# A change to a kernel

A Trainium2 kernel in raw Bass. Each change is traced through the code before it is run; then its result is given, and at the end why.

## The inputs

From the reference program:

~~~python
kernel_name = 'mk_xattn_ffn_d2_seqx_r4_f62e88'
~~~

The reference program's inputs, by name, type and shape:

~~~text
x: float32 [4, 1024, 256]
ctx_768: float32 [4, 64, 192]
mask_BxS2_bk0: bool [4, 64]
L0_xattn_W_q: float32 [256, 512]
L0_xattn_W_k: float32 [192, 512]
L0_xattn_W_v: float32 [192, 512]
L0_xattn_W_o: float32 [512, 256]
L0_xattn_b_o: float32 [256]
L0_ffn_Wr: float32 [256, 8]
L0_ffn_W1: float32 [8, 256, 1024]
L0_ffn_W2: float32 [8, 1024, 256]
L1_xattn_w_q: float32 [256, 1024]
L1_xattn_w_k: float32 [192, 1024]
L1_xattn_w_v: float32 [192, 1024]
L1_xattn_w_o: float32 [1024, 256]
L1_xattn_b_o: float32 [256]
L1_ffn_Wg: float32 [256, 8]
L1_ffn_W11: float32 [8, 256, 512]
L1_ffn_W12: float32 [8, 256, 512]
L1_ffn_W2: float32 [8, 512, 256]
~~~

## The kernel

This version passes the check below. Parts that the changes do not touch are left out, as marked.

~~~python
from contextlib import ExitStack
import numpy as np
import concourse.bass as bass
import concourse.mybir as mybir
from concourse.alu_op_type import AluOpType as ALU
F32 = mybir.dt.float32
F32R = mybir.dt.float32r
BF16 = mybir.dt.bfloat16
I32 = mybir.dt.int32
U8 = mybir.dt.uint8
ACT = mybir.ActivationFunctionType
AX = mybir.AxisListType
P = 128
B, SEQ, D = 4, 1024, 256
TOK = B * SEQ
NT = TOK // P
KC = D // P
KEYS, CTX, DH = 64, 192, 64
CP = CTX // 2
E = 8
EPS = 1e-5
BIG = -3.3895313892515355e38
G = 4
# ... lines 24 to 34 left out
def is_int(v):
    return isinstance(v, (int, np.integer))
# ... lines 37 to 41 left out
        self.eng, self.sem, self.base, self.n, self.j = eng, sem, round_ * n, n, 0
# ... lines 43 to 49 left out
    def __init__(self, eng, sem, start, steps, need=wait):
        self.eng, self.sem, self.start, self.steps, self.need, self.j = eng, sem, start, list(steps), need, 0
# ... lines 52 to 69 left out
    def need(eng, sem, value):
        if not is_int(value) or value > 0:
            eng.wait_ge(sem, base.get(sem, 0) + value)
    return need
class Program:
    def __init__(self, nc):
        self.nc = nc
        self.keep = ExitStack()
        self.shared = {}
    def sb(self, name, shape, dt=F32):
        return self.keep.enter_context(self.nc.sbuf_tensor(name, shape, dt))
    def at(self, kib, name, shape, dt=F32):
        size = int(np.prod(shape[1:])) * mybir.dt.size(dt)
        assert int(kib * 1024) % 32 == 0 and kib * 1024 + size <= ARENA * 1024, (name, kib, size)
        return self.nc.alloc_sbuf_tensor_at(name, shape, dt, offset=self.arena + int(kib * 1024))
    def sem(self, name):
        return self.nc.alloc_semaphore(name=name)
    def both(self, name):
        if name not in self.shared:
            self.shared[name] = self.sem(name)
        return self.shared[name]
ARENA = 172
HALF = 1 / 16
def constants(p, ins):
    p.arena = p.nc.sbuf_base + -p.nc.sbuf_base % 512
    pad = p.arena - (p.nc.sbuf_base + -p.nc.sbuf_base % 32)
    p.keep.enter_context(p.nc.sbuf_tensor("arena", [P, ARENA * 256 + pad // 4], F32))
# ... lines 97 to 110 left out
    p.factor0 = p.sb("factor0", [P, NT])
# ... lines 112 to 117 left out
    p.s_zero, p.s_zeroed = p.sem("zero_memset"), p.sem("zero_fill")
    p.s_const, p.s_sel, p.s_vec, p.s_head = (p.sem(n) for n in ("const_memset", "const_select", "const_vector", "first_head"))
    st = Stage()
    def loads(e):
        for q in range(4):
            t = slice(q * NT // 4, (q + 1) * NT // 4)
            e.dma_start(p.x[:, t, 0:D], ins["x"].rearrange("(t p) d -> p t d", p=P)[:, t, :]).then_inc(p.s_x[q], 16)
        e.wait_ge(p.s_zero, 1)
        for q in range(E):
            e.dma_start(p.d0[q * CAP:(q + 1) * CAP, :].rearrange("(p r) d -> p (r d)", p=P),
                        p.zero[:, :]).then_inc(p.s_zeroed, 16)
            r0, n = E * CAP + q * SEQ // 2, SEQ // 2
            e.dma_start(p.d0[r0:r0 + n, :].rearrange("(p r) d -> p (r d)", p=P),
                        p.zero[:, 0:n // P * D]).then_inc(p.s_zeroed, 16)
        e.dma_start(p.d1[IDLE_ROW:IDLE_ROW + T1, :].rearrange("(p r) d -> p (r d)", p=P),
                    p.zero[:, 0:T1 // P * DW]).then_inc(p.s_zeroed, 16)
        e.dma_start(p.out[TOK:TOK + T1, :].rearrange("(p r) d -> p (r d)", p=P),
                    p.zero[:, 0:T1 // P * D]).then_inc(p.s_zeroed, 16)
    def gpsimd(e):
# ... lines 137 to 144 left out
        e.iota(p.iota_i[:, :], pattern=[[P, NT]], base=0, channel_multiplier=1).then_inc(p.s_sel, 1)
    def vector(e):
        e.memset(p.zero[:, :], 0.0).then_inc(p.s_zero, 1)
# ... lines 148 to 152 left out
        e.tensor_copy(p.first_head[:, 0:KEYS], p.ones_b[0:1, 0:KEYS]).then_inc(p.s_head, 1)
        e.tensor_scalar(p.first_head[:, KEYS:P], p.ones_b[0:1, KEYS:P], 0.0, None, ALU.mult).then_inc(p.s_head, 1)
    st.loads, st.gpsimd, st.vector = loads, gpsimd, vector
    return st
ZEROED = 16 * (2 * E + 2)
VECTOR = 2 * E + 1
def attention_setup(p, layer, ins, base, before):
    H = 8 if layer == 0 else 16
    PR, W, INNER = H // 2, H * KEYS, H * DH
    NB = W // 512
    n = f"L{layer}_"
    at = lambda kib, name, *shape: p.at(kib, n + name, *shape)
    if layer == 0:
        m_hi, m_lo = (at(k, x, [P, B, KC, W], F32R) for k, x in ((0, "m_hi"), (16, "m_lo")))
        n_hi, n_lo = (at(k, x, [P, B, PR, D], F32R) for k, x in ((32, "n_hi"), (48, "n_lo")))
        masked = at(64, "masked", [1, B, W], BF16)
# ... lines 169 to 175 stand in the diff
        keep_u = at(135, "keep_u", [P, B * KEYS], U8)
# ... lines 177 to 217 stand in the diff
            for h in range(2):
                e.wait_ge(before.s_st[h], 16 * E)
# ... lines 220 to 257 stand in the diff
            need(e, s_wo, 16)
# ... lines 259 to 265 stand in the diff
            mm = e.matmul(o, vd[:, r, b, :], wo[:, r, :], start=True, stop=(r > 0))
            if r == 0:
# ... lines 268 to 277 stand in the diff
            e.activation(n_hi[:, b, r, :], n_ps(b * PR + r), ACT.Copy).then_inc(s_nhi, 1)
    def vector(e):
        for j in range(E):
            e.memset(p.next[:, :, j:j + 1], float(j * (CAP if layer == 0 else ROOM))).then_inc(s_next, 1)
        if layer == 0:
# ... lines 283 to 302 stand in the diff
                                keep[0:1, b, :, :].to_broadcast([1, H, KEYS]),
                                -BIG, BIG, ALU.mult, ALU.add).then_inc(s_masked, 1)
    def vector_bias(e):
        need(e, s_bo, 16)
# ... lines 307 to 318 stand in the diff
            need(e, s_nhi, b * PR + r + 1)
# ... lines 320 to 334 stand in the diff
    ps = p.psum
    m_hi, m_lo, n_hi, n_lo, masked, wr = setup.m_hi, setup.m_lo, setup.n_hi, setup.n_lo, setup.masked, p.wr[layer]
    H = 8 if layer == 0 else 16
    CH = 1 if layer == 0 else 2
    RA = 5 if layer == 0 else 12
    NR = 18 if layer == 0 else 24
    PR, W = H // 2, H * KEYS
    NB = W // 512
    TC = T1 // P
    n = f"L{layer}_"
    GROUPS = [(a, a + G) for a in range(0, NT - G, G)] + [(NT - 4, NT - 2), (NT - 2, NT)]
    FIRST, LAST = -8, NT + 5
    LAG = 10 if layer == 0 else 9
    RING = 12
    at = lambda kib, name, shape, dt=F32: p.at(kib, n + name, shape, dt)
# ... lines 350 to 375 left out
    ranks = small("ranks", [P, G + 1, E])
    f1, r1, r2, r3, r4 = (small(x, [P, G, 1]) for x in ("f1", "r1", "r2", "r3", "r4"))
    if layer == 0:
        stage = at(82.25, "stage", [P, RING, D])
        own_row = small("own_row", [P, NT, 1])
    else:
        row1 = small("row1", [P, NT, CH], I32)
        rowf = small("rowf", [P, G, CH])
# ... lines 384 to 388 left out
        num_i = small("num_i", [P, NT1], I32)
        base_row = small("base", [P, 1, E])
        first = small("first", [P, NT1, 1])
        ra, rb = (small(x, [P, NT1, 1]) for x in ("ra", "rb"))
        tail_i = small("tail_i", [P, E], I32)
        assert place["next"] <= 160
# ... lines 395 to 401 stand in the diff
    s_bn1, s_ag1, s_bn2, s_ag2 = S("stats1"), S("mean_var1"), S("stats2"), S("mean_var2")
    s_eps, s_rs, s_nb2 = S("var_eps"), S("rstd"), S("neg_mean2")
    s_xn, s_xT, s_xThi, s_xTlo = S("xn"), S("xT"), S("xT_hi"), S("xT_lo")
    s_sim, s_mx, s_exp, s_rcp, s_p = (S(x) for x in ("scores", "max", "exp", "reciprocal", "prob"))
    s_pT, s_pThi, s_pTlo, s_out, s_res = (S(x) for x in ("pT", "pT_hi", "pT_lo", "output", "residual"))
    s_xf, s_xfT, s_xfTc, s_lgp, s_lg = (S(x) for x in ("xf", "xfT", "xfT_copied", "logits", "logits_copied"))
    s_route, s_rexp, s_pos, s_posr = (S(x) for x in ("routing", "route_exp", "ranks", "ranks_copied"))
    s_scat, s_store = [S(f"scattered{j}") for j in range(RING)], [S(f"x_stored{j}") for j in range(4)]
    s_const = S("own_rows")
    S_BANK, T_BANK, O_BANK, X_BANK = 0, 4, 6, 7
    RANK0 = 256
    LOGITS = slice(RANK0 + (G + 1) * E, RANK0 + (G + 2) * E)
    ok = lambda t: 0 <= t < NT
    flat = lambda ap: ap.rearrange("p a b -> p (a b)")
    iters = range(FIRST, LAST)
    def scores_ps(t):
        return flat(ps[:, S_BANK + (t % 2) * NB:S_BANK + (t % 2 + 1) * NB, :])
    def pT_ps():
        return flat(ps[:, T_BANK:T_BANK + NB, :])
# ... lines 421 to 441 left out
    def sync(e):
        if layer == 1:
            out_t = p.out[0:TOK, :].rearrange("(t p) d -> p t d", p=P)
            for t in range(NT):
                need(e, s_res, t + 1)
                e.dma_start(out_t[:, t, :], p.x[:, t, 0:D]).then_inc(s_store[t % 4], 16)
# ... lines 448 to 461 left out
    def tensor(e):
        e.wait_ge(p.s_sel, 3)
        for t in iters:
# ... lines 465 to 475 left out
            if ok(t):
                need(e, s_p, t + 1)
                need(e, s_pTlo, t)
                for r in range(PR):
                    mm = e.transpose(ps[:, T_BANK + r // 4, (r % 4) * P:(r % 4 + 1) * P],
# ... lines 481 to 485 left out
            if ok(t + 4):
                need(e, s_xn, t + 5)
                for c in range(KC):
                    mm = e.transpose(ps[:, X_BANK, c * P:(c + 1) * P], xn[:, t % 2, c * P:(c + 1) * P],
                                     p.ident[:, :])
                mm.then_inc(s_xT, 1)
            if ok(t - 2):
                need(e, s_xf, t - 1)
                for c in range(KC):
                    mm = e.transpose(ps[:, X_BANK, 256 + c * P:256 + (c + 1) * P],
                                     rows2(t - 2)[:, c * P:(c + 1) * P], p.ident[:, :])
                mm.then_inc(s_xfT, 1)
            if ok(t + 3):
# ... lines 499 to 501 left out
                for q in range(NB):
# ... lines 503 to 505 left out
                    for c in range(KC):
                        for j, (a, m) in enumerate(((xT_hi, m_hi), (xT_lo, m_hi), (xT_hi, m_lo))):
                            mm = e.matmul(bank, a[:, (t + 3) % 2, c, :], m[:, b, c, q * 512:(q + 1) * 512],
# ... lines 509 to 515 left out
            if ok(t):
# ... lines 517 to 519 left out
                for r in range(PR):
                    for j, (a, m) in enumerate(((pT_hi, n_hi), (pT_lo, n_hi), (pT_hi, n_lo))):
                        mm = e.matmul(o, a[:, r, :], m[:, b, r, :], start=(r == 0 and j == 0),
                                      stop=(r == PR - 1 and j == 2))
                mm.then_inc(s_out, 1)
            if ok(t - 2):
                need(e, s_xfTc, t - 1)
                for c in range(KC):
                    mm = e.matmul(ps[:, O_BANK, LOGITS], xfT[:, c, :], wr[:, c, :], start=(c == 0), stop=(c == KC - 1))
                mm.then_inc(s_lgp, 1)
            g = rank_at(t)
            if g is not None:
                N = GROUPS[g][1] - GROUPS[g][0]
# ... lines 533 to 537 left out
                for j in range(N):
                    mm = e.matmul(ps[:, O_BANK, RANK0 + N * E:RANK0 + (N + 1) * E], p.ones_b[:, :], oh_b[:, j, :],
                                  start=(j == 0), stop=(j == N - 1))
                mm.then_inc(s_pos, 1)
    def scalar(e):
        for t in iters:
            if ok(t + 8) and t < -4:
                setup.scalar_m(e, t + 8)
            if -4 <= t < 0:
                setup.scalar_n(e, t + 4)
            if ok(t):
                need(e, s_pT, t + 1)
                e.activation(flat(pT_hi[:, :, :]), pT_ps(), ACT.Copy).then_inc(s_pThi, 1)
            if ok(t + 4):
                need(e, s_xT, t + 5)
                need(e, s_xfT, cnt(t - 2))
                e.activation(flat(xT_hi[:, t % 2, :, :]), ps[:, X_BANK, 0:D], ACT.Copy).then_inc(s_xThi, 1)
            if ok(t - 2):
                need(e, s_xfT, t - 1)
                e.activation(flat(xfT[:, :, :]), ps[:, X_BANK, 256:512], ACT.Copy).then_inc(s_xfTc, 1)
            for g, (a, b) in enumerate(GROUPS):
                if t == rank_iter(g):
                    need(e, s_route, g * NR + 2)
                    e.activation(ex[:, 0:b - a, :], sh[:, 0:b - a, :], ACT.Exp).then_inc(s_rexp, 1)
            if ok(t + 2):
                q = t % 2
                need(e, s_mx, t + 3)
                need(e, s_pT, cnt(t))
                for h in range(H):
                    last = e.activation(prob[q][:, h * KEYS:(h + 1) * KEYS], scores_ps(t)[:, h * KEYS:(h + 1) * KEYS],
                                        ACT.Exp, bias=nmx[:, q, h, :], accum_out=sm[:, q, h, :])
                last.then_inc(s_exp, 1)
            if ok(t - 1):
                i = t % 4
                need(e, s_nb2, t)
                if layer == 0:
                    need(e, s_scat[(t - 1) % RING], 16 * ((t - 1) // RING))
                else:
                    need(e, s_store[(t - 1) % 4], 16 * ((t - 1) // 4 + 1))
                e.activation(rows2(t - 1), p.x[:, t - 1, 0:D], ACT.Identity, bias=nb2[:, i:i + 1],
                             scale=rs[:, i, 0:1]).then_inc(s_xf, 1)
    def gpsimd(e):
        def scatter(u):
            need(e, s_route, routed(u))
            need(e, s_xf, u + 1)
            for c in range(CH):
                dst = p.d0 if layer == 0 else p.d1
                idx = p.row0[:, u:u + 1] if layer == 0 else row1[:, u, c:c + 1]
                src = rows2(u) if layer == 0 else p.x[:, u, :]
                e.indirect_dma_start(dst[:, :], bass.IndirectOffsetOnAxis(ap=idx, axis=0),
                                     src, None).then_inc(s_scat[u % RING], 16)
        if layer == 1:
            for h in range(2):
                e.wait_ge(before.s_st[h], 16 * E)
        for t in iters:
            if ok(t + 1):
                q = (t + 1) % 2
                need(e, s_rcp, t + 2)
                pr = prob[q][:, :].rearrange("p (h k) -> p h k", h=H)
                e.tensor_tensor(pr, pr, rc[:, q, :, :].to_broadcast([P, H, KEYS]), ALU.mult).then_inc(s_p, 1)
            if layer == 1 and t == 1:
                setup.need(e, setup.s_n, setup.NS)
# ... lines 600 to 609 stand in the diff
            if t < NT - 1:
                for u in scattered_at(t):
                    scatter(u)
            if ok(t - 1) or ok(t + 6):
                lo, hi = pair(t)
                i = t % 4
# ... lines 616 to 620 left out
                if ok(t - 1):
                    need(e, s_rs, nrs(t))
                    e.tensor_scalar(nb2[:, i:i + 1], mv[:, i, 0, 0:1], -1.0, rs[:, i, 0:1],
                                    ALU.mult, ALU.mult).then_inc(s_nb2, 1)
            if t >= NT - 1:
                for u in scattered_at(t):
                    scatter(u)
    def routing(e, g):
        a, b = GROUPS[g]
        N = b - a
# ... lines 631 to 683 left out
        else:
            both = [P, N, CH, E]
# ... lines 686 to 727 left out
    def vector(e):
# ... lines 729 to 737 left out
        for t in iters:
# ... lines 739 to 742 left out
            if t == 1 and layer == 1:
                e.memset(zero[:, :], 0.0).then_inc(s_zero, 1)
# ... lines 745 to 756 left out
            if g is not None:
                N = GROUPS[g][1] - GROUPS[g][0]
                e.tensor_copy(flat(ranks[:, 0:N + 1, :]), ps[:, O_BANK, RANK0:RANK0 + (N + 1) * E]).then_inc(s_posr, 1)
            if ok(t - 3):
                g = [a <= t - 3 < b for a, b in GROUPS].index(True)
                a, b = GROUPS[g]
                e.tensor_copy(lg[:, (g % 2) * G + t - 3 - a, :], ps[:, O_BANK, LOGITS]).then_inc(s_lg, 1)
                if t - 3 == b - 1:
                    todo.append((g, routing(e, g)))
                    todo[-1][1].add_wait(s_lg, b)
            def more(k):
                k = 2 * NR if t >= NT else k
                while todo and k > 0:
                    g, s = todo[0]
                    before = s.j
                    s.more(k, (s_rexp, s_posr) if t < rank_iter(g) else (s_posr,) if t == rank_iter(g) else ())
                    k -= s.j - before
# ... lines 774 to 776 left out
            if ok(t + 2):
                need(e, s_sim, t + 3)
# ... lines 779 to 783 left out
            if ok(t):
                need(e, s_pThi, t + 1)
                e.tensor_tensor(flat(pT_lo[:, :, :]), pT_ps(), flat(pT_hi[:, :, :]).bitcast(F32),
                                ALU.subtract).then_inc(s_pTlo, 1)
            if ok(t - 1):
                need(e, s_bn2, t)
                e.bn_aggr(mv[:, t % 4, 0, :], stats[:, t % 2, 0, :]).then_inc(s_ag2, 1)
# ... lines 791 to 797 stand in the diff
                e.wait_ge(p.s_x[(t + 6) // (NT // 4)], 16)
            if ok(t + 6):
                need(e, s_cmb, t + 7 if layer == 1 else 0)
                e.bn_stats(stats[:, t % 2, 1, :], x6).then_inc(s_bn1, 1)
            more(1)
# ... lines 803 to 806 left out
            if ok(t + 4):
                need(e, s_xThi, t + 5)
                need(e, s_xfTc, cnt(t - 2))
                e.tensor_tensor(flat(xT_lo[:, t % 2, :, :]), ps[:, X_BANK, 0:D],
                                flat(xT_hi[:, t % 2, :, :]).bitcast(F32), ALU.subtract).then_inc(s_xTlo, 1)
            more(2)
            if ok(t + 5):
# ... lines 814 to 816 left out
                e.tensor_scalar(xn[:, (t + 1) % 2, :], p.x[:, t + 5, 0:D], mv[:, i, 1, 0:1], rs[:, i, 1:2],
                                ALU.subtract, ALU.mult).then_inc(s_xn, 1)
            more(2)
        assert not todo
        if layer == 1:
            plan(e)
# ... lines 823 to 829 stand in the diff
                               s_pT, s_pThi, s_pTlo, s_out, s_res, s_xf, s_xfT, s_xfTc, s_lgp, s_lg)}
    st.done |= {s: nrs(LAST) for s in (s_eps, s_rs)}
    st.done |= {s: len(GROUPS) for s in (s_rexp, s_pos, s_posr)}
    st.done |= {s_scat[r]: 16 * CH * len(range(r, NT, RING)) for r in range(RING)}
    st.done |= {s_route: NR * len(GROUPS), s_const: 1}
    return st
def experts_capacity(p, ins, setup, rows_from):
    ps = p.psum
# ... lines 838 to 840 left out
    at = lambda kib, name, shape, dt=F32: p.at(kib, n + name, shape, dt)
    pair = lambda name, k0, k1, shape: [at(k, f"{name}{j}", shape, F32R) for j, k in enumerate((k0, k1))]
    w1, w2 = at(98, "w1", [P, KC, F0]), at(106, "w2", [P, F0 // P, D])
    w1_hi, w1_lo = pair("w1_hi", 114, 0, [P, KC, F0]), pair("w1_lo", 122, 8, [P, KC, F0])
    w2_hi, w2_lo = pair("w2_hi", 130, 80.5, [P, FC, D]), pair("w2_lo", 138, 88.5, [P, FC, D])
    h_hi, h_lo = (at(k, x, [P, 2, FC, 3 * P], F32R) for k, x in ((16 + HALF, "h_hi"), (40 + HALF, "h_lo")))
    raw = at(64.5, "raw", [P, 2, KC * F1])
# ... lines 848 to 851 left out
    S = lambda name: p.sem(n + name)
    s_w1, s_w2, s_x = S("w1_loaded"), S("w2_loaded"), S("x_loaded")
    s_w1hi, s_w1lo, s_w2hi, s_w2lo, s_used = S("w1_hi"), S("w1_lo"), S("w2_hi"), S("w2_lo"), S("weights_used")
    s_xT, s_xThi, s_xTlo, s_up = S("xT"), S("xT_hi"), S("xT_lo"), S("up")
    s_hhi, s_hlo, s_dn, s_y, s_st = S("h_hi"), S("h_lo"), S("down"), S("y_copied"), [S("y_stored0"), S("y_stored1")]
# ... lines 857 to 861 left out
    UP_BANK, Y_BANK = 0, 6
    X_BANK = 0
# ... lines 864 to 880 left out
    def load_raw(q, e, j):
        wait(q, s_rlo, 2 * e + j - 1)
        q.dma_start(raw[:, j, :].rearrange("p (c f) -> p c f", c=KC),
                    ins[("w11", "w12")[j]][e, :, :].rearrange("(c p) f -> p c f", p=P)).then_inc(s_raw[j], 16)
    def store_raw(q, e, j):
        q.wait_ge(s_rhi, 2 * e + j + 1)
# ... lines 887 to 893 stand in the diff
        rows_from.need(q, rows_from.s_out, NT)
        for j in range(2):
# ... lines 896 to 901 stand in the diff
            if e + 1 < E:
                load_x(q, e + 1)
            else:
                late(q)
            store_raw(q, e, 0)
            if e + 2 < E:
                load_w1(q, e + 2)
            if e + 1 < E:
                load_raw(q, e + 1, 0)
            store_raw(q, e, 1)
            if e + 2 < E:
                load_w2(q, e + 2)
            if e + 1 < E:
                load_raw(q, e + 1, 1)
            for h, (c0, cn) in enumerate(HALVES):
                q.wait_ge(s_y, TC * e + c0 + cn)
                q.dma_start(rows[:, e, c0:c0 + cn, :], y[:, h, 0:cn, :]).then_inc(s_st[h], 16)
    def transposes(q, e):
        q.wait_ge(s_x, 16 * (e + 1))
        wait(q, s_hlo, 2 * FC * e)
        for c in range(TC):
            for kc in range(KC):
                mm = q.transpose(ps[:, X_BANK + c, kc * P:(kc + 1) * P],
                                 xin[:, c, kc * P:(kc + 1) * P], p.ident[:, :])
            mm.then_inc(s_xT, 1)
    def tensor(q):
        transposes(q, 0)
        def up(e, par, h):
            c0, cn = HALVES[h]
            q.wait_ge(s_xTlo, TC * e + TC)
            if h == 0:
                q.wait_ge(s_w1lo, e + 1)
            for m in range(FC):
                i = (2 * e + h) * FC + m
                wait(q, s_hlo, i - 3)
                bank = ps[:, UP_BANK + m % 4, 0:cn * P]
                k = 0
                for c in range(KC):
                    for a, x in ((w1_hi, xT_hi), (w1_hi, xT_lo), (w1_lo, xT_hi)):
                        mm = q.matmul(bank, a[par][:, c, m * P:(m + 1) * P], x[:, c, c0 * P:(c0 + cn) * P],
                                      start=(k == 0), stop=(k == 3 * KC - 1))
                        k += 1
                mm.then_inc(s_up, 1)
        def down(e, par, h):
            c0, cn = HALVES[h]
            if h == 0:
                q.wait_ge(s_w2lo, e + 1)
            q.wait_ge(s_hlo, (2 * e + h + 1) * FC)
            for c in range(cn):
                i = TC * e + c0 + c
                wait(q, s_y, i - 1)
                bank = ps[:, Y_BANK + (c0 + c + par) % 2, 0:D]
                k = 0
                for m in range(FC):
                    for a, w in ((h_hi, w2_hi), (h_lo, w2_hi), (h_hi, w2_lo)):
                        mm = q.matmul(bank, a[:, h, m, c * P:(c + 1) * P], w[par][:, m, :],
                                      start=(k == 0), stop=(k == 3 * FC - 1))
                        k += 1
                mm.then_inc(s_dn, 1)
        def body(e, par, last=False):
            up(e, par, 0)
            up(e, par, 1)
            down(e, par, 0)
            if not last:
# ... lines 966 to 975 stand in the diff
            q.activation(w2_hi[par][:, :, :], w2[:, :, :], ACT.Copy).then_inc(s_w2hi, 1)
        def split_x(e):
            for c in range(TC):
                q.wait_ge(s_xT, TC * e + c + 1)
                if c == 0:
                    wait(q, s_up, 2 * FC * e)
                q.activation(xT_hi[:, :, c * P:(c + 1) * P],
                             ps[:, X_BANK + c, 0:D].rearrange("p (k t) -> p k t", k=KC),
                             ACT.Copy).then_inc(s_xThi, 1)
        def hidden(e, h, last):
            cn = HALVES[h][1]
            for m in range(FC):
                q.wait_ge(s_up, (2 * e + h) * FC + m + 1)
# ... lines 989 to 991 left out
                if m == 3 and (h == 0 or last):
                    split_raw(e, h)
        def split_raw(e, j):
            q.wait_ge(s_raw[j], 16 * (e + 1))
            wait(q, s_rlo, 2 * e + j)
# ... lines 997 to 1004 stand in the diff
            if not last:
                split_w1(e + 1, 1 - par)
                split_w2(e + 1, 1 - par)
                split_raw(e, 1)
                split_x(e + 1)
        pairs(q, lambda e, par: body(e, par, is_int(e) and e == E - 1))
    def vector(q):
        def split_w(e, par):
            q.wait_ge(s_w1hi, e + 1)
            q.tensor_tensor(w1_lo[par][:, :, :], w1[:, :, :], w1_hi[par][:, :, :].bitcast(F32),
                            ALU.subtract).then_inc(s_w1lo, 1)
        def split_x(e):
            for c in range(TC):
                q.wait_ge(s_xThi, TC * e + c + 1)
                q.tensor_tensor(xT_lo[:, :, c * P:(c + 1) * P],
                                ps[:, X_BANK + c, 0:D].rearrange("p (k t) -> p k t", k=KC),
                                xT_hi[:, :, c * P:(c + 1) * P].bitcast(F32), ALU.subtract).then_inc(s_xTlo, 1)
        def hidden(e, h):
            cn = HALVES[h][1]
            for m in range(FC):
                q.wait_ge(s_hhi, (2 * e + h) * FC + m + 1)
                q.scalar_tensor_tensor(h_lo[:, h, m, 0:cn * P], ps[:, UP_BANK + m % 4, 0:cn * P], 0.0,
                                       h_hi[:, h, m, 0:cn * P].bitcast(F32), ALU.max,
                                       ALU.subtract).then_inc(s_hlo, 1)
        def outputs(e, par, h):
            c0, cn = HALVES[h]
            wait(q, s_st[h], 16 * e)
            for c in range(cn):
# ... lines 1033 to 1035 left out
                q.tensor_copy(y[:, h, c, :], ps[:, Y_BANK + (c0 + c + par) % 2, 0:D]).then_inc(s_y, 1)
# ... lines 1037 to 1048 left out
    def gpsimd(q):
        def split_w(e, par):
            q.wait_ge(s_w2hi, e + 1)
            q.tensor_tensor(w2_lo[par][:, :, :], w2[:, :, :], w2_hi[par][:, :, :].bitcast(F32),
                            ALU.subtract).then_inc(s_w2lo, 1)
# ... lines 1054 to 1065 left out
    st = Stage()
    st.sync, st.tensor, st.scalar, st.gpsimd, st.vector = sync, tensor, scalar, gpsimd, vector
    st.s_w1lo, st.s_w2lo, st.s_up, st.s_y, st.s_st = s_w1lo, s_w2lo, s_up, s_y, s_st
    st.s_rlo, st.s_sthi, st.s_stlo = s_rlo, s_sthi, s_stlo
    st.UPS, st.YS = 2 * FC, TC * E
    return st
def experts_top2(p, ins, rows_from):
    ps = p.psum
# ... lines 1074 to 1076 left out
    at = lambda kib, name, shape, dt=F32: p.at(kib, n + name, shape, dt)
# ... lines 1078 to 1087 left out
    S = lambda name: p.sem(n + name)
    s_w, s_w2, s_x = ([S(f"{x}_loaded{j}") for j in range(2)] for x in ("w1", "w2", "x"))
    s_xT, s_xThi, s_xTlo, s_w2hi, s_w2lo = S("xT"), S("xT_hi"), S("xT_lo"), S("w2_hi"), S("w2_lo")
    s_up, s_sg, s_hf, s_hhi, s_hlo, s_dn, s_y = (S(x) for x in ("up", "silu", "h", "h_hi", "h_lo", "down", "y_scaled"))
    s_mt, s_add = S("meta_steps"), S("rows_added")
    UP_BANK, X_BANK, Y_BANK = 0, 4, 6
# ... lines 1094 to 1109 left out
    def sync(q):
        def expert(i):
            return q.value_load(p.tab[0:1, 1, i:i + 1] if is_int(i) else p.tab[0:1, 1, bass.ds(i, 1)], min_val=0, max_val=E - 1)
        def changed(i):
            return q.value_load(p.tab[0:1, 2, i:i + 1] if is_int(i) else p.tab[0:1, 2, bass.ds(i, 1)], min_val=0, max_val=1)
        def load_up(i, par):
            e = expert(i)
            new = None if is_int(i) and i < 2 else changed(i)
            wait(q, s_up, FC * (i - 1))
            land(q, i)
            q.dma_start(up_w[:, par, :, :, :, :].rearrange("p j w c f -> p (j w c f)").bitcast(F32),
                        up_d[e, :, :], cond=new).then_inc(s_w[par], 16)
        def load_w2(i, par):
            e = expert(i)
            new = None if is_int(i) and i < 2 else changed(i)
            wait(q, s_w2lo, i - 1)
            land(q, i)
            q.dma_start(w2[:, par, :, :], w2_d[:, e, :, :], cond=new).then_inc(s_w2[par], 16)
        def load_x(i, par):
            r = q.value_load(p.tab[0:1, 0, i:i + 1] if is_int(i) else p.tab[0:1, 0, bass.ds(i, 1)], min_val=0, max_val=IDLE_ROW)
            wait(q, s_mt, NM * (i - 1))
            wait(q, s_xT, i - 1)
            land(q, i)
            q.dma_start(xin[:, par, :, :],
                        d1[bass.ds(r, T1), :].rearrange("(c p) d -> p c d", p=P)).then_inc(s_x[par], 16)
        q.wait_ge(rows_from.s_tab, 2)
        rows_from.need(q, rows_from.s_sim, NT)
        load_up(0, 0)
        load_w2(0, 0)
        rows_from.rows_landed(q)
        load_x(0, 0)
        def body(i, par, last):
            if not last:
                load_up(i + 1, 1 - par)
                load_x(i + 1, 1 - par)
                load_w2(i + 1, 1 - par)
        tiles_loop(q, body)
    def tensor(q):
        def transposes(i, par):
            q.wait_ge(s_x[par], 16 * nth(i))
            wait(q, s_xTlo, i)
            for c in range(TC):
                for kc in range(KC):
                    mm = q.transpose(ps[:, X_BANK + kc, c * P:(c + 1) * P],
                                     xin[:, par, c, kc * P:(kc + 1) * P], p.ident[:, :])
            mm.then_inc(s_xT, 1)
        def down(i, par):
            wait(q, s_w2lo, i + 1)
            wait(q, s_hlo, (i + 1) * FC)
            for c in range(TC):
                wait(q, s_y, TC * i + c - 1)
                k = 0
                for m in range(FC):
                    for a, w in ((h_hi, w2_hi), (h_lo, w2_hi), (h_hi, w2_lo)):
                        mm = q.matmul(ps[:, Y_BANK + c, 0:D], a[:, par, m, c * P:(c + 1) * P], w[:, par, m, :],
# ... lines 1165 to 1167 left out
        def body(i, par, last):
            q.wait_ge(s_xTlo, i + 1)
            q.wait_ge(s_w[par], 16 * nth(i))
            for m in range(FC):
                wait(q, s_hf, i * FC + m - 3)
                for half in range(2):
                    bank = ps[:, UP_BANK + m, half * T1:(half + 1) * T1]
                    k = 0
                    for c in range(KC):
                        for w, x in ((0, xT_hi), (0, xT_lo), (1, xT_hi)):
                            mm = q.matmul(bank, up_w[:, par, half, w, c, m * P:(m + 1) * P], x[:, c, :],
# ... lines 1179 to 1191 left out
    def scalar(q):
        def split_w2(i, par):
            q.wait_ge(s_w2[par], 16 * nth(i))
            wait(q, s_dn, TC * (i - 1))
            q.activation(w2_hi[:, par, :, :], w2[:, par, :, :], ACT.Copy).then_inc(s_w2hi, 1)
        def split_x(i, par):
            q.wait_ge(s_xT, i + 1)
            q.activation(xT_hi[:, :, :], ps[:, X_BANK:X_BANK + KC, 0:T1], ACT.Copy).then_inc(s_xThi, 1)
        def hidden_hi(i, par, m):
            q.wait_ge(s_hf, i * FC + m + 1)
            if m == 0:
                wait(q, s_dn, TC * (i - 1))
            q.activation(h_hi[:, par, m, :], hf[:, m, :], ACT.Copy).then_inc(s_hhi, 1)
        def body(i, par, last):
            for m in range(FC):
                q.wait_ge(s_up, i * FC + m + 1)
                wait(q, s_hf, (i - 1) * FC + m + 1)
                q.activation(sg[:, m, :], ps[:, UP_BANK + m, 0:T1], ACT.Silu).then_inc(s_sg, 1)
                if m == 0:
                    split_w2(i, par)
                if 0 < m < 3:
                    hidden_hi(i, par, m - 1)
            if not last:
                split_x(i + 1, 1 - par)
            for m in (2, 3):
                hidden_hi(i, par, m)
        split_x(0, 0)
        tiles_loop(q, body)
    def vector(q):
# ... lines 1221 to 1224 left out
        def split_w2(i, par):
            q.wait_ge(s_w2hi, i + 1)
            q.tensor_tensor(w2_lo[:, par, :, :], w2[:, par, :, :], w2_hi[:, par, :, :].bitcast(F32),
                            ALU.subtract).then_inc(s_w2lo, 1)
# ... lines 1229 to 1244 left out
        def outputs(i, par):
            for c in range(TC):
                wait(q, s_dn, TC * i + c + 1)
                wait(q, s_mt, NM * (i + 1))
                q.tensor_scalar(y[:, par, c, :], ps[:, Y_BANK + c, 0:D], wt[:, par, c, :], None,
                                ALU.mult).then_inc(s_y, 1)
        def body(i, par, last):
            small = meta(i, par)
            for m in range(FC):
                q.wait_ge(s_sg, i * FC + m + 1)
                wait(q, s_hlo, (i - 1) * FC + m + 1)
                q.tensor_tensor(hf[:, m, :], ps[:, UP_BANK + m, T1:2 * T1], sg[:, m, :],
                                ALU.mult).then_inc(s_hf, 1)
# ... lines 1258 to 1277 left out
    def gpsimd(q):
        def add(i, par):
            wait(q, s_add, 16 * TC * i)
            for c in range(TC):
                wait(q, s_y, TC * i + c + 1)
                land(q, i)
                q.indirect_dma_start(p.out[:, :], bass.IndirectOffsetOnAxis(ap=dest[:, par, c, :], axis=0),
                                     y[:, par, c, :], None, compute_op=ALU.add).then_inc(s_add, 16)
        def body(i, par, last):
            if not is_int(i) or i > 0:
# ... lines 1288 to 1292 left out
        q.wait_ge(s_add, 16 * TC * NT1)
    st = Stage()
    st.sync, st.tensor, st.scalar, st.gpsimd, st.vector = sync, tensor, scalar, gpsimd, vector
    return st
def build(nc, ins, out):
    p = Program(nc)
# ... lines 1299 to 1304 stand in the diff
    setup0 = attention_setup(p, 0, ins, {}, None)
    att0 = attention(p, 0, ins, setup0, {}, None)
    exp0 = experts_capacity(p, ins, setup0, att0)
    setup1 = attention_setup(p, 1, ins, setup0.done, exp0)
    att1 = attention(p, 1, ins, setup1, att0.done, exp0)
    exp1 = experts_top2(p, ins, att1)
# ... lines 1311 to 1335 stand in the diff
        @block.vector
        def _(e):
            first.vector(e)
            setup0.vector(e)
            att0.vector(e)
            exp0.vector(e)
            setup1.vector(e)
# ... lines 1343 to 1345 left out
        def _(e):
            first.gpsimd(e)
            setup0.gpsimd(e)
            att0.gpsimd(e)
            exp0.gpsimd(e)
            setup1.gpsimd(e)
# ... lines 1352 to 1354 left out
def kernel(x, ctx_768, mask_BxS2_bk0, L0_xattn_W_q, L0_xattn_W_k, L0_xattn_W_v, L0_xattn_W_o, L0_xattn_b_o,
# ... lines 1356 to 1372 left out
    ins = {name: nc.dram_tensor("in_" + name, v.shape, mybir.dt.from_np(v.dtype), kind="ExternalInput").ap()
# ... lines 1374 to 1378 left out
~~~

## The check

Each version is built for the chip and then run in the instruction-level simulator with its race detector on. The run must end, and the outputs must be finite and agree with the reference within bounds. A version can fail by a data race, a semaphore race, a deadlock, NaN or inf, wrong values, a read of memory that it has not written, or a refusal by the build. The simulator fills memory that was never written with NaN and refuses most reads of bytes that still belong to an earlier tile.

## Change 1, to the kernel above

~~~diff
--- before.py
+++ after.py
@@ -169,7 +169,7 @@
         ctxT = at(98, "ctxT", [CP, 2, B * KEYS])
         wk, wv = (at(k, x, [CP, 2, INNER]) for k, x in ((100, "wk"), (104, "wv")))
         wqT = at(108, "wqT", [P, PR, D])
-        kd, vd = (at(k, x, [P, PR, B, P]) for k, x in ((112, "kd"), (120, "vd")))
+        kT, vd = at(112, "kT", [P, PR, B * KEYS]), at(120, "vd", [P, PR, B, P])
         wo = at(128, "wo", [P, PR, D])
         bo = at(132, "bo", [1, D])
         bo_hi, bo_lo = (at(k, x, [1, D], F32R) for k, x in ((133, "bo_hi"), (134, "bo_lo")))
@@ -177,41 +177,62 @@
         keep = at(136, "keep", [P, B, 1, KEYS])
     else:
         m_hi, m_lo = (at(k, x, [P, B, KC, W], F32R) for k, x in ((0, "m_hi"), (32, "m_lo")))
-        kd = at(64, "kd", [P, PR, B, P])
         bo = at(80, "bo", [1, D])
         bo_hi, bo_lo = (at(k, x, [1, D], F32R) for k, x in ((81, "bo_hi"), (162, "bo_lo")))
         n_hi, n_lo = (at(k, x, [P, B, PR, D], F32R) for k, x in ((82, "n_hi"), (114, "n_lo")))
-        ctxT = at(98, "ctxT", [CP, 2, B * KEYS])
-        wk, wv = (at(k, x, [CP, 2, INNER]) for k, x in ((100, "wk"), (108, "wv")))
-        wqT = at(116, "wqT", [P, PR, D])
+        kv = at(0, "kv", [P, 2 * PR, B * KEYS])
+        ctxT = at(151, "ctxT", [CP, 2, B * KEYS])
+        wk, wv = (at(k, x, [CP, 2, INNER]) for k, x in ((153, "wk"), (161, "wv")))
+        kT = at(98, "kT", [P, PR, B * KEYS])
+        wqT = at(106, "wqT", [P, PR, D])
         vd = at(146, "vd", [P, PR, B, P])
         wo = at(164, "wo", [P, PR, D])
         masked = None
-    s_w, s_wo, s_zero, s_kv, s_kvc = (p.both(x) for x in ("ctx_wk_loaded", "wo_loaded", "kd_vd_zero", "kv", "kv_copied"))
+    s_w, s_wo, s_zero, s_kv, s_kvc = (p.both(x) for x in ("ctx_wk_loaded", "wo_loaded", "vd_zero", "kv", "kv_copied"))
     s_m, s_mhi, s_mlo = (p.both(x) for x in ("m", "m_hi", "m_lo"))
     s_n, s_nhi, s_nlo = (p.both(x) for x in ("n", "n_hi", "n_lo"))
     s_wv, s_wq, s_next = (p.both(x) for x in ("wv_loaded", "wq_loaded", "next_row_set"))
     s_bo, s_wr, s_bohi = (p.both(x) for x in ("bo_loaded", "wr_loaded", "bo_hi"))
     if layer == 0:
         s_keep, s_keep_u, s_masked = (p.sem(n + x) for x in ("keep", "mask_loaded", "masked"))
+    else:
+        s_kvst, s_k, s_v = (p.sem(n + x) for x in ("kv_stored", "k_loaded", "v_loaded"))
     need = counted(base)
     ps = p.psum
-    RING_M = 4 // NB
+    RING_M = 4
     N_BANK, RING_N = 4, 3
+    UNITS = 2 * PR // 4
+    KV_BANKS = (0, 1, 2, 3) if layer == 0 else (5, 7)
+    def kv_ps(j):
+        return ps[:, KV_BANKS[j % len(KV_BANKS)], 0:B * KEYS]
+    def m_bank(j, h):
+        return (j + 2) % RING_M * 2 + h
     def m_ps(j):
-        return ps[:, j % RING_M * NB:(j % RING_M + 1) * NB, :].rearrange("p a b -> p (a b)")
+        return ps[:, m_bank(j, 0):m_bank(j, 0) + 2, 0:B * KEYS].rearrange("p h (b k) -> p h b k", b=B)
+    def m_to(t, j):
+        r, c = j // KC, j % KC
+        return t[:, :, c, r * P:(r + 1) * P].rearrange("p b (h k) -> p h b k", h=2)
     def n_ps(j):
         return ps[:, N_BANK + j % RING_N, 0:D]
-    def loads(e):
+    def context_loads(e):
         if layer == 0:
             e.dma_start(keep_u[:, :], ins["mask"].to_broadcast([P, B * KEYS])).then_inc(s_keep_u, 16)
         else:
+            e.wait_ge(p.s_zeroed, ZEROED)
+        e.dma_start(ctxT[:, :, :], ins["ctxT"].rearrange("(c p) k -> p c k", p=CP)).then_inc(s_w, 16)
+        e.dma_start(wk[:, :, :], ins[f"wk{layer}"].rearrange("(c p) n -> p c n", p=CP)).then_inc(s_w, 16)
+        e.dma_start(wv[:, :, :], ins[f"wv{layer}"].rearrange("(c p) n -> p c n", p=CP)).then_inc(s_wv, 16)
+    def kv_store(e):
+        for j in range(2):
+            need(e, s_kvc, (j + 1) * PR)
+            e.dma_start(p.kv1[j, :, :], kv[:, j * PR:(j + 1) * PR, :].rearrange("p r k -> p (r k)")).then_inc(s_kvst, 16)
+    def loads(e):
+        if layer == 1:
             e.wait_ge(before.s_w1lo, E)
             e.wait_ge(before.s_w2lo, E)
             e.wait_ge(before.s_up, before.UPS * (E - 1))
-        e.dma_start(ctxT[:, :, :], ins["ctxT"].rearrange("(c p) k -> p c k", p=CP)).then_inc(s_w, 16)
-        e.dma_start(wk[:, :, :], ins[f"wk{layer}"].rearrange("(c p) n -> p c n", p=CP)).then_inc(s_w, 16)
-        e.dma_start(wv[:, :, :], ins[f"wv{layer}"].rearrange("(c p) n -> p c n", p=CP)).then_inc(s_wv, 16)
+            e.wait_ge(s_kvst, 32)
+            e.dma_start(kT[:, :, :].rearrange("p r k -> p (r k)"), p.kv1[0, :, :]).then_inc(s_k, 16)
         e.dma_start(wqT[:, :, :], ins[f"wqT{layer}"].rearrange("(r p) d -> p r d", p=P)).then_inc(s_wq, 16)
     def late_loads(e):
         if layer == 1:
@@ -220,38 +241,53 @@
             e.wait_ge(before.s_rlo, 2 * E)
             e.wait_ge(before.s_sthi, 16 * 2 * E)
             e.wait_ge(before.s_stlo, 16 * 2 * E)
+            need(e, s_zero, 1)
+            for h in range(2):
+                q = slice(h * DH, (h + 1) * DH)
+                for r in range(PR):
+                    e.dma_start(vd[q, r, :, h * KEYS:(h + 1) * KEYS],
+                                p.kv1[1, q, r * B * KEYS:(r + 1) * B * KEYS].rearrange("p (b k) -> p b k", b=B)).then_inc(s_v, 16)
         e.dma_start(wo[:, :, :], ins[f"wo{layer}"].rearrange("(r p) d -> p r d", p=P)).then_inc(s_wo, 16)
         e.dma_start(bo[:, :], ins[f"bo{layer}"]).then_inc(s_bo, 16)
         e.dma_start(p.wr[layer][:, :, :], ins[f"wr{layer}"].rearrange("(c p) e -> p c e", p=P)).then_inc(s_wr, 16)
     def gpsimd(e):
         if layer == 1:
+            e.wait_ge(before.s_up, before.UPS * E)
+        e.memset(vd[:, :, :, :], 0.0).then_inc(s_zero, 1)
+        if layer == 1:
             e.wait_ge(before.s_rlo, 2 * E)
             e.wait_ge(before.s_sthi, 16 * 2 * E)
             e.wait_ge(before.s_stlo, 16 * 2 * E)
-        e.memset(kd[:, :, :, :], 0.0).then_inc(s_zero, 1)
+    def tensor_kv(e, before_rows=None):
+        need(e, s_w, 32)
         if layer == 1:
-            e.wait_ge(before.s_up, before.UPS * E)
-        e.memset(vd[:, :, :, :], 0.0).then_inc(s_zero, 1)
-    def tensor(e):
-        need(e, s_w, 32)
+            before_rows.need(e, before_rows.s_xfTc, NT)
         for j in range(2 * PR):
             if j == PR:
                 need(e, s_wv, 16)
             w, r = (wk, j) if j < PR else (wv, j - PR)
-            need(e, s_kvc, j - 3)
+            need(e, s_kvc, j - len(KV_BANKS) + 1)
             for c in range(2):
-                mm = e.matmul(ps[:, j % 4, 0:B * KEYS], w[:, c, r * P:(r + 1) * P], ctxT[:, c, :],
-                              start=(c == 0), stop=(c == 1))
+                mm = e.matmul(kv_ps(j), w[:, c, r * P:(r + 1) * P], ctxT[:, c, :], start=(c == 0), stop=(c == 1))
             mm.then_inc(s_kv, 1)
         need(e, s_kvc, 2 * PR)
-        need(e, s_wq, 16)
-    def tensor_m(e, b):
-        for c in range(KC):
-            j = b * KC + c
+    def scalar_kv(e):
+        for j in range(2 * PR):
+            need(e, s_kv, j + 1)
+            e.activation(kv[:, j, :], kv_ps(j), ACT.Copy, scale=DH ** -0.5 if j < PR else 1.0).then_inc(s_kvc, 1)
+    def tensor_m(e, i):
+        if i == 0:
+            need(e, s_wq, 16)
+            if layer == 1:
+                e.wait_ge(s_k, 16)
+                e.wait_ge(before.s_y, before.YS)
+        for j in range(i * UNITS, (i + 1) * UNITS):
             need(e, s_mlo, j - RING_M + 1)
-            for r in range(PR):
-                mm = e.matmul(ps[:, j % RING_M * NB + r // 4, (r % 4) * P:(r % 4 + 1) * P],
-                              wqT[:, r, c * P:(c + 1) * P], kd[:, r, b, :], start=True, stop=True)
+            r, c = j // KC, j % KC
+            for h in range(2):
+                q = slice(h * DH, (h + 1) * DH)
+                mm = e.matmul(ps[:, m_bank(j, h), 0:B * KEYS], wqT[q, r, c * P:(c + 1) * P], kT[q, r, :],
+                              start=True, stop=True)
             mm.then_inc(s_m, 1)
     def tensor_n(e, b):
         if b == 0:
@@ -259,7 +295,8 @@
             need(e, s_bohi, 2)
             e.wait_ge(p.s_head, 2)
             if layer == 1:
-                e.wait_ge(before.s_y, before.YS)
+                e.wait_ge(s_v, 16 * 2 * PR)
+            need(e, s_mlo, st.MS - 2)
         for r in range(PR):
             need(e, s_nlo, b * PR + r - RING_N + 1)
             o = n_ps(b * PR + r)
@@ -268,10 +305,10 @@
                 e.matmul(o, p.first_head[:, :], bo_hi[:, :], start=False, stop=False)
                 mm = e.matmul(o, p.first_head[:, :], bo_lo[:, :], start=False, stop=True)
             mm.then_inc(s_n, 1)
-    def scalar_m(e, b):
-        for j in range(b * KC, (b + 1) * KC):
+    def scalar_m(e, i):
+        for j in range(i * UNITS, (i + 1) * UNITS):
             need(e, s_m, j + 1)
-            e.activation(m_hi[:, j // KC, j % KC, :], m_ps(j), ACT.Copy).then_inc(s_mhi, 1)
+            e.activation(m_to(m_hi, j), m_ps(j), ACT.Copy).then_inc(s_mhi, 1)
     def scalar_n(e, b):
         for r in range(PR):
             need(e, s_n, b * PR + r + 1)
@@ -283,20 +320,19 @@
             e.wait_ge(s_keep_u, 16)
             e.tensor_copy(keep[:, :, 0, :], keep_u[:, :].rearrange("p (b k) -> p b k", b=B)).then_inc(s_keep, 1)
             e.wait_ge(s_keep, 1)
-        need(e, s_zero, 2)
-        for j in range(2 * PR):
-            d, r = (kd, j) if j < PR else (vd, j - PR)
-            need(e, s_kv, j + 1)
-            for h in range(2):
-                q = slice(h * DH, (h + 1) * DH)
-                to, kv = d[q, r, :, h * KEYS:(h + 1) * KEYS], ps[q, j % 4, 0:B * KEYS].rearrange("p (b k) -> p b k", b=B)
-                if j >= PR:
-                    cp = e.tensor_copy(to, kv)
-                elif layer == 0:
-                    cp = e.scalar_tensor_tensor(to, kv, DH ** -0.5, keep[q, :, 0, :], ALU.mult, ALU.mult)
+        if layer == 0:
+            for j in range(2 * PR):
+                need(e, s_kv, j + 1)
+                if j < PR:
+                    e.scalar_tensor_tensor(kT[:, j, :], kv_ps(j), DH ** -0.5, keep[:, :, 0, :].rearrange("p b k -> p (b k)"),
+                                           ALU.mult, ALU.mult).then_inc(s_kvc, 1)
                 else:
-                    cp = e.tensor_scalar(to, kv, DH ** -0.5, None, ALU.mult)
-            cp.then_inc(s_kvc, 1)
+                    need(e, s_zero, 1)
+                    for h in range(2):
+                        q = slice(h * DH, (h + 1) * DH)
+                        cp = e.tensor_copy(vd[q, j - PR, :, h * KEYS:(h + 1) * KEYS],
+                                           kv_ps(j)[q, :].rearrange("p (b k) -> p b k", b=B))
+                    cp.then_inc(s_kvc, 1)
         if layer == 0:
             for b in range(B):
                 e.tensor_scalar(masked[:, b, :].rearrange("p (h k) -> p h k", h=H),
@@ -307,12 +343,11 @@
         e.tensor_copy(bo_hi[:, :], bo[:, :]).then_inc(s_bohi, 1)
         need(e, s_bohi, 1)
         e.tensor_tensor(bo_lo[:, :], bo[:, :], bo_hi[:, :].bitcast(F32), ALU.subtract).then_inc(s_bohi, 1)
-    def vector_m(e, b):
-        for j in range(b * KC, (b + 1) * KC):
+    def vector_m(e, i):
+        for j in range(i * UNITS, (i + 1) * UNITS):
             need(e, s_mhi, j + 1)
-            e.tensor_tensor(m_lo[:, j // KC, j % KC, :], m_ps(j), m_hi[:, j // KC, j % KC, :].bitcast(F32),
-                            ALU.subtract).then_inc(s_mlo, 1)
-        if b == B - 1:
+            e.tensor_tensor(m_to(m_lo, j), m_ps(j), m_to(m_hi, j).bitcast(F32), ALU.subtract).then_inc(s_mlo, 1)
+        if i == 3:
             vector_bias(e)
     def vector_n(e, b):
         for r in range(PR):
@@ -320,15 +355,17 @@
             e.tensor_tensor(n_lo[:, b, r, :], n_ps(b * PR + r), n_hi[:, b, r, :].bitcast(F32),
                             ALU.subtract).then_inc(s_nlo, 1)
     st = Stage()
-    st.loads, st.late_loads, st.gpsimd, st.tensor, st.vector = loads, late_loads, gpsimd, tensor, vector
+    st.context_loads, st.loads, st.late_loads, st.gpsimd, st.vector = context_loads, loads, late_loads, gpsimd, vector
+    st.tensor_kv, st.scalar_kv, st.kv_store = tensor_kv, scalar_kv, kv_store
+    st.s_kvst = s_kvst if layer == 1 else None
     st.tensor_m, st.tensor_n, st.scalar_m, st.scalar_n, st.vector_m, st.vector_n = \
         tensor_m, tensor_n, scalar_m, scalar_n, vector_m, vector_n
     st.m_hi, st.m_lo, st.n_hi, st.n_lo, st.masked = m_hi, m_lo, n_hi, n_lo, masked
     st.s_m, st.s_mlo, st.s_n, st.s_nlo, st.s_wr, st.s_next = s_m, s_mlo, s_n, s_nlo, s_wr, s_next
     st.s_masked = s_masked if layer == 0 else None
-    st.MS, st.NS = B * KC, B * PR
+    st.MS, st.NS = 2 * PR, B * PR
     st.need = need
-    st.done = {s_w: 32, s_wo: 16, s_zero: 2, s_kv: 2 * PR, s_kvc: 2 * PR, s_m: st.MS, s_mhi: st.MS, s_mlo: st.MS,
+    st.done = {s_w: 32, s_wo: 16, s_zero: 1, s_kv: 2 * PR, s_kvc: 2 * PR, s_m: st.MS, s_mhi: st.MS, s_mlo: st.MS,
                s_n: st.NS, s_nhi: st.NS, s_nlo: st.NS, s_wv: 16, s_wq: 16, s_next: E, s_bo: 16, s_wr: 16, s_bohi: 2}
     return st
 def attention(p, layer, ins, setup, base, before):
@@ -395,7 +432,6 @@
         zero = at(160, "zero", [P, TC * DW])
         s_num, s_tb, s_tab, s_tail, s_zero = (p.sem(n + x) for x in ("number", "table_steps", "table", "tails_zeroed", "zero"))
         got = at(64, "got", [P, G, D])
-        got_first = at(142, "got_first", [P, G, D])
     S = p.both
     need = counted(base)
     s_got, s_cmb = [S(f"gathered{j}") for j in range(G)], S("combined")
@@ -600,10 +636,7 @@
                 e.iota(num_i[:, :], pattern=[[1, NT1]], base=0, channel_multiplier=0).then_inc(s_num, 1)
             if layer == 1 and ok(t + 8):
                 need(e, s_cmb, cnt(t + 4))
-                if t == G - 8:
-                    setup.need(e, setup.s_m, setup.MS)
-                to = got_first if t + 8 < G else got
-                e.indirect_dma_start(to[:, t % G, :], None, p.d0[:, :],
+                e.indirect_dma_start(got[:, t % G, :], None, p.d0[:, :],
                                      bass.IndirectOffsetOnAxis(ap=p.row0[:, t + 8:t + 9], axis=0)).then_inc(s_got[t % G], 16)
             if layer == 0 and t == LAG:
                 e.wait_ge(p.s_zeroed, ZEROED)
@@ -791,7 +824,7 @@
             x6 = p.x[:, t + 6, 0:D] if ok(t + 6) else None
             if ok(t + 6) and layer == 1:
                 need(e, s_got[(t + 6) % G], 16 * ((t + 6) // G + 1))
-                e.scalar_tensor_tensor(x6, (got_first if t + 6 < G else got)[:, (t + 6) % G, :], p.factor0[:, t + 6:t + 7], x6,
+                e.scalar_tensor_tensor(x6, got[:, (t + 6) % G, :], p.factor0[:, t + 6:t + 7], x6,
                                        ALU.mult, ALU.add).then_inc(s_cmb, 1)
             more(per - 2)
             if ok(t + 6) and layer == 0 and (t + 6) % (NT // 4) == 0:
@@ -823,7 +856,7 @@
     st = Stage()
     st.sync, st.tensor, st.scalar, st.gpsimd, st.vector = sync, tensor, scalar, gpsimd, vector
     st.tails, st.rows_landed, st.x_stored, st.need = tails, rows_landed, x_stored, need
-    st.s_out, st.s_sim, st.s_lg, st.s_posr = s_out, s_sim, s_lg, s_posr
+    st.s_out, st.s_sim, st.s_lg, st.s_posr, st.s_xfTc = s_out, s_sim, s_lg, s_posr, s_xfTc
     st.s_tab = s_tab if layer == 1 else None
     st.GROUPS = len(GROUPS)
     st.done = {s: NT for s in (s_bn1, s_ag1, s_bn2, s_ag2, s_nb2, s_xn, s_xT, s_xThi, s_xTlo, s_sim, s_mx, s_exp, s_rcp, s_p,
@@ -887,7 +920,7 @@
         q.dma_start(p.up1[e, :, j, 0, :], raw_hi[:, :].bitcast(F32)).then_inc(s_sthi, 16)
         q.wait_ge(s_rlo, 2 * e + j + 1)
         q.dma_start(p.up1[e, :, j, 1, :], raw_lo[:, :].bitcast(F32)).then_inc(s_stlo, 16)
-    def sync(q, late):
+    def sync(q, kv_store, late):
         setup.need(q, setup.s_nlo, setup.NS)
         load_w1(q, 0)
         load_w2(q, 0)
@@ -896,6 +929,7 @@
             load_raw(q, 0, j)
         rows_from.rows_landed(q)
         load_x(q, 0)
+        kv_store(q)
         load_w1(q, 1)
         load_w2(q, 1)
         for e in range(E):
@@ -966,10 +1000,12 @@
                 transposes(q, e + 1)
             down(e, par, 1)
         pairs(q, lambda e, par: body(e, par, is_int(e) and e == E - 1))
-    def scalar(q):
+    def scalar(q, kv, s_kvst):
         def split_w1(e, par):
             q.wait_ge(s_w1, 16 * (e + 1))
             wait(q, s_dn, TC * (e - 1))
+            if is_int(e) and e == 1:
+                q.wait_ge(s_kvst, 32)
             q.activation(w1_hi[par][:, :, :], w1[:, :, :], ACT.Copy).then_inc(s_w1hi, 1)
         def split_w2(e, par):
             q.wait_ge(s_w2, 16 * (e + 1))
@@ -997,8 +1033,9 @@
             wait(q, s_sthi, 16 * (2 * e + j))
             q.activation(raw_hi[:, :], raw[:, j, :], ACT.Copy).then_inc(s_rhi, 1)
         split_w1(0, 0)
+        split_w2(0, 0)
+        kv(q)
         split_x(0)
-        split_w2(0, 0)
         def body(e, par, last=False):
             hidden(e, 0, last)
             hidden(e, 1, last)
@@ -1299,6 +1336,7 @@
     p.out = out
     p.d0 = nc.dram_tensor("rows0", [D0_ROWS, D], F32, kind="Internal").ap()
     p.d1 = nc.dram_tensor("rows1", [D1_ROWS, DW], F32, kind="Internal").ap()
+    p.kv1 = nc.dram_tensor("kv1", [2, P, 8 * B * KEYS], F32, kind="Internal").ap()
     p.up1 = nc.dram_tensor("up1", [E, P, 2, 2, KC * F1], F32, kind="Internal").ap()
     p.s_land = p.sem("landing")
     first = constants(p, ins)
@@ -1311,25 +1349,27 @@
     with nc.Block() as block:
         @block.sync
         def _(e):
+            setup0.context_loads(e)
             setup0.loads(e)
             setup0.late_loads(e)
             first.loads(e)
-            exp0.sync(e, setup1.loads)
+            setup1.context_loads(e)
+            exp0.sync(e, setup1.kv_store, setup1.loads)
             setup1.late_loads(e)
             att1.sync(e)
             exp1.sync(e)
         @block.tensor
         def _(e):
-            setup0.tensor(e)
+            setup0.tensor_kv(e)
             att0.tensor(e)
+            setup1.tensor_kv(e, att0)
             exp0.tensor(e)
-            setup1.tensor(e)
             att1.tensor(e)
             exp1.tensor(e)
         @block.scalar
         def _(e):
             att0.scalar(e)
-            exp0.scalar(e)
+            exp0.scalar(e, setup1.scalar_kv, setup1.s_kvst)
             att1.scalar(e)
             att1.tails(e)
             exp1.scalar(e)
~~~

### Trace

**1. Hunks in order.**
- Layout, layer 0: `kd` becomes `kT` [P,4,256] at 112 (4 KiB); `vd` stays at 120.
- Layout, layer 1: `kv` at 0 (16 KiB), `ctxT` 151, `wk` 153, `wv` 161, `kT` 98, `wqT` 106; `kd` is gone.
- Semaphores: new `s_kvst`, `s_k`, `s_v`; `s_zero` counts 1 per layer.
- PSUM helpers: `kv_ps` uses banks 0-3 in layer 0 and 5, 7 in layer 1. `m_bank` uses pairs of banks.
- Loads: `context_loads` is split from `loads`. `kv_store` writes DRAM `kv1`. `loads` and `late_loads` read it back.
- gpsimd: one `vd` memset. `tensor_kv` and `scalar_kv` are new; `tensor_m`, `scalar_m`, `vector_m` go by units.
- Vector: the kv copies remain for layer 0 only.
- `attention`: `got_first` is removed, `s_xfTc` exported.
- `experts_capacity`: `kv_store` after `load_x(q, 0)`; `kv(q)` before `split_x(0)`; a wait on `s_kvst`.
- `build`: new order on sync and tensor; on scalar, `exp0.scalar` gets `setup1.scalar_kv` and `setup1.s_kvst`.

**2. Is the layer-0 M product right in size and tile?** `UNITS` = 2·4/4 = 2, so calls i = 0..3 cover j = 0..7, and `MS` = 8. j = 0 gives r 0, c 0, banks 4 and 5; j = 1 banks 6, 7; j = 2 banks 0, 1; j = 7 banks 2, 3. Each h contracts 64 partitions of `wqT[q, ...]` and `kT[q, r, :]`, both starting at 0 or both at 64, so the row tiles match. The Trainium skill's PSUM page says different row tiles may not write one bank at once. h = 0 and h = 1 use different banks, which meets it. Reuse after four units waits `need(e, s_mlo, j - RING_M + 1)`.

**3. Does N meet M in banks 4-6?** In layer 0, j = 4 uses 4 and 5, j = 5 uses 6 and 7, and j = 6, 7 use 0-3. `need(e, s_mlo, st.MS - 2)` means 6 units are drained, which is j = 0..5. In layer 1 `UNITS` = 4 and `MS` = 16; j = 12, 13 use 4-7, and 14 done units cover them. Closed.

**4. Values of the new kv path in layer 1.** `kv[:, j, :]` takes scale `DH ** -0.5` for j < 8 and 1.0 after. `kv1[j]` is [128, 2048]; the slice of 8 by 256 flattens to 2048. `kT` reads `kv1[0]` back at the same size. `vd[q, r, :, ...]` takes [64, 4, 64] from a 256-wide column slice, 16 DMAs, and `e.wait_ge(s_v, 16 * 2 * PR)` is 256. The zero half comes from the memset, and `need(e, s_zero, 1)` is 2 in layer 1 on the base of 1. Agrees.

**5. Can `kv` at 0-16 KiB overwrite a live buffer?** Layer 0 keeps `m_hi` there, read by the score matmuls of `att0`. `scalar_kv` waits `s_kv`, raised by matmuls placed after `att0.tensor`. The skill's TensorE page says matmuls complete in program order, so the score reads are over. Later `w1_hi[1]` (0-8) and `w1_lo[1]` (8-16) land there. `split_w1` at e = 1 waits `s_kvst` 32, and `w1_lo` waits `s_w1hi`. That needs `is_int(e)` for the first trip; `pairs` is among the left-out lines.

**6. PSUM in layer-1 `tensor_kv`.** Bank 7 holds `att0`'s transposes; `before_rows.need(e, before_rows.s_xfTc, NT)` waits for the last ScalarE read. Bank 5 lies outside layer 0's single T bank. `need(e, s_kvc, 2 * PR)` at the end drains both banks before `exp0.tensor` begins. Closed.

**7. Deadlock?** Sync runs `load_x(q, 0)`, then `kv_store` waiting `s_kvc` 8+8 and 8+16. ScalarE reaches `kv(q)` after `split_w1(0,0)` and `split_w2(0,0)`, whose loads were issued before `kv_store`. PE needs `s_w` and `s_wv`, issued earlier still. No cycle appears.

**8. Space at 151-169.** `xT_hi`, `xT_lo` and others are placed in left-out lines, so their overlap cannot be settled. Writes that follow ScalarE's `split_x(0)` come after `kv(q)`, by which time every kv matmul has completed.

**9. `got` at 64 without `got_first`.** Layer 1 no longer places `kd` there. `setup1.gpsimd` still waits `s_rlo`, `s_sthi`, `s_stlo`, so the `raw` contents are consumed before the first gather on that queue. Closed.

**10. What orders the shared load semaphores?** `s_w` and `s_wv` come from `p.both`, so both layers use the same two. Layer 0: sync issues `ctxT` and `wk` with `.then_inc(s_w, 16)` each, and PE waits `need(e, s_w, 32)`, an absolute 32. Layer 1 previously issued its loads behind `before.s_w1lo`, `E`, far after PE had passed that wait. Now `setup1.context_loads` follows `first.loads` on sync, and its only gate is `e.wait_ge(p.s_zeroed, ZEROED)`.

What does that gate imply? `ZEROED` = 16·18 = 288, the completions of the zero-fill DMAs: 2 per q for 8 q, plus two. They need only `p.s_zero`, raised by the first VectorE memset. Neither waits on PE, nor on the `ctxT`, `wk` or `wv` DMAs of layer 0.

**11. Does sharing the sync queue order them?** The skill's DMA page says completion is not FIFO per issuing engine, and that two DMAs in flight on one semaphore can let a wait pass before the earlier one has landed. Take `ctxT` of layer 0 at 16 and `wk` of layer 0 still moving: once `s_zeroed` is 288, layer 1's `ctxT` may add 16, so `s_w` reads 32 and PE starts on an unfinished `wk`. Likewise `need(e, s_wv, 16)` can be met by layer 1's `wv`. Even where layer 0 landed, nothing puts PE's wait for 32 before the increments to 64. No other wait on sync between the two groups closes this: `setup0.loads` has none in layer 0, the `late_loads` waits shown are for layer 1, and `first.loads` waits only `p.s_zero`.

**12. Weighing.** The increments of layer 1 on `s_w` and `s_wv` are unordered with layer 0's waits at 32 and 16 on every schedule, so a race detector that follows semaphore order should report it early, before any wrong value. The data race it could cause on `wk` is secondary, since it needs a late DMA. The `pairs` question and the unseen layout remain lesser possibilities. The forecast is a semaphore race.

Verdict before the run: it fails with a semaphore race (chance of passing: 13 in 100).

### Result

The version passed the check.

## Why change 1 passed

A near version failed with a data race:

~~~text
RaceCondition: Serialization hazard (Pool instruction with Q7 core 4 writing SBUF partitions 64-79 then Pool instruction with Q7 core 0 writing SBUF partitions 64-79): the earlier instruction is Pool instruction #11 and engine Pool is only synchronized with Pool instructions through #7 when the current instruction issues; two Q7 cores both reading, or both writing, the same 16 SBUF partitions at the same time can corrupt data and hang the Pool engine (seen on trn2 hardware). Make the Pool engine wait for the earlier instruction's completion before it issues the current one.
Earlier instruction:
[cut]
~~~

From that version to this one (the hunks that bear on the fault; 4 others are left out):

~~~diff
--- before.py
+++ after.py
@@ -240,4 +242,5 @@
             e.wait_ge(before.s_sthi, 16 * 2 * E)
             e.wait_ge(before.s_stlo, 16 * 2 * E)
+            need(e, s_zero, 1)
             for h in range(2):
                 q = slice(h * DH, (h + 1) * DH)
@@ -251,6 +254,5 @@
         if layer == 1:
             e.wait_ge(before.s_up, before.UPS * E)
-        for h in range(2):
-            e.memset(vd[h * DH:(h + 1) * DH, :, :, (1 - h) * KEYS:(2 - h) * KEYS], 0.0).then_inc(s_zero, 1)
+        e.memset(vd[:, :, :, :], 0.0).then_inc(s_zero, 1)
         if layer == 1:
             e.wait_ge(before.s_rlo, 2 * E)
@@ -326,4 +328,5 @@
                                            ALU.mult, ALU.mult).then_inc(s_kvc, 1)
                 else:
+                    need(e, s_zero, 1)
                     for h in range(2):
                         q = slice(h * DH, (h + 1) * DH)
@@ -363,5 +366,5 @@
     st.MS, st.NS = 2 * PR, B * PR
     st.need = need
-    st.done = {s_w: 32, s_wo: 16, s_zero: 2, s_kv: 2 * PR, s_kvc: 2 * PR, s_m: st.MS, s_mhi: st.MS, s_mlo: st.MS,
+    st.done = {s_w: 32, s_wo: 16, s_zero: 1, s_kv: 2 * PR, s_kvc: 2 * PR, s_m: st.MS, s_mhi: st.MS, s_mlo: st.MS,
                s_n: st.NS, s_nhi: st.NS, s_nlo: st.NS, s_wv: 16, s_wq: 16, s_next: E, s_bo: 16, s_wr: 16, s_bohi: 2}
     return st
~~~

The rule is the message's: two Q7 cores may not both be writing the same 16 SBUF partitions, even at different bytes. In a Pool compute instruction the cores are counted from the operand's start partition.

The place most easily broken is the zeroing of `vd`. The line that keeps it right is `e.memset(vd[:, :, :, :], 0.0).then_inc(s_zero, 1)`: it starts at partition 0, so core 4 has 64-79, as in any 128-partition Pool instruction before it.

The near version had `for h in range(2)` with `vd[h * DH:(h + 1) * DH, ...]`. At h = 1 the operand starts at 64, so core 0 writes 64-79. The earlier half, at 0-63, never reaches 64-79. Pool instruction #11 is therefore likely a 128-partition instruction of `first.gpsimd`; the cut message does not name it.

One memset now also clears the halves that data fills, so writers must follow it. VectorE has `need(e, s_zero, 1)` before its layer-0 copies. The layer-1 `vd` loads have the same line, which becomes 2 on the base of 1 that `s_zero: 1` in `st.done` gives.

On a chip. No chip run of this version is shown, and a pass in the simulator leaves that open.

The trace in hindsight. Steps 10 and 11 went wrong. They held that `e.wait_ge(p.s_zeroed, ZEROED)` implies nothing about layer 0's loads, assuming that non-FIFO completion settles it. The DMA page also says that the semaphore increment lands only after every earlier write from that SDMA engine, across queues. The zero fills have 128 partitions outermost on both sides, hence k = 16. Sync issues them after `ctxT`, `wk` and `wv`, so 288 means that layer 0's data and increments have landed on every engine. Layer 1 therefore cannot help `s_w` reach 32 or `s_wv` reach 16; later increments only raise values that already satisfy `wait_ge`. Step 12 was therefore wrong too: its forecast of a semaphore race on `s_w` and `s_wv` did not come true, and its secondary data race on `wk` falls on the same reading.

Step 4 used the memset for its zeros and checked `s_zero`, but no step asked from which partition the Pool operand starts. The new single memset showed it. Steps 2 and 3 recount correctly.

To carry over. When a change alters a Pool memset's partition range, check that its start partition gives each 16-partition group the same Q7 core as the unfinished Pool instruction before it. Before calling a shared DMA semaphore unordered, check whether a full k = 16 completion wait on later DMAs already covers the earlier ones.
